# A change to a kernel

A Trainium2 kernel in Tile for eight cores. Each change is traced through the code before it is run; then its result is given, and at the end why.

## The reference

~~~python
import numpy as np
import jax
import jax.numpy as jnp
def _softmax(x, axis=-1):
    return jax.nn.softmax(x, axis=axis)
def _gelu(x):
    return jax.nn.gelu(x, approximate=True)
def _silu(x):
    return jax.nn.silu(x)
def _sigmoid(x):
    return jax.nn.sigmoid(x)
def _layernorm(x, axis=-1, eps=1e-05):
    m = jnp.mean(x, axis=axis, keepdims=True)
    v = jnp.var(x, axis=axis, keepdims=True)
    return (x - m) / jnp.sqrt(v + eps)
def _scatter_add(tgt, idx, src, axis=0):
    return tgt.at[idx].add(src)
def _segment_sum(src, seg, n):
    return jax.ops.segment_sum(src, seg, n)
kernel_name = 'mk_metaformer_d1_conv_nchw256_r4_142b62'
def setup_float32(seed: int=0):
    np.random.seed(seed)
    _w = jnp.asarray
    def _rec_inputs():
        import jax
        import jax.numpy as jnp
        _gk = jax.random.key(0)
        x = -0.0003929 + 0.9999 * jax.random.normal(jax.random.fold_in(_gk, 1), (16, 64, 32, 32), jnp.float32)
        return x
    x = _rec_inputs()
    def _L0_conv_setup():
        import jax, jax.numpy as jnp
        import numpy as np
        from jax import lax
        DN = ('NCHW', 'OHWI', 'NCHW')
        key = jax.random.key(0)
        k1, k2 = jax.random.split(key)
        N, C_IN, H, W, C_OUT, K = (16, 64, 32, 32, 64, 3)
        x = jax.random.normal(k1, (N, C_IN, H, W), dtype=jnp.float32)
        stdv = 1.0 / np.sqrt(C_IN * K * K)
        weight = jax.random.uniform(k2, (C_OUT, K, K, C_IN), dtype=jnp.float32, minval=-stdv, maxval=stdv)
        return {'x': x, 'weight': weight}
    _L0_conv_all = _L0_conv_setup()
    _L0_conv_in = {k: v for k, v in _L0_conv_all.items() if k in ('weight',)}
    del _L0_conv_all
    def _L0_ffn_setup():
        import math
        import jax, jax.numpy as jnp
        import numpy as np
        CAPACITY_FACTOR = 1.25
        TOP_K = 2
        LN_EPS = 1e-05
        def _layer_norm(x, gamma, beta):
            mu = jnp.mean(x, axis=-1, keepdims=True)
            var = jnp.var(x, axis=-1, keepdims=True)
            return (x - mu) * jax.lax.rsqrt(var + LN_EPS) * gamma + beta
        key = jax.random.key(0)
        ks = jax.random.split(key, 4)
        B, S, D, F, E = (8, 1024, 64, 128, 8)
        x = jax.random.normal(ks[0], (B, S, D), dtype=jnp.float32)
        Wr = jax.random.normal(ks[1], (D, E), dtype=jnp.float32) / np.sqrt(D)
        br = jnp.zeros((E,), jnp.float32)
        W1 = jax.random.normal(ks[2], (E, D, F), dtype=jnp.float32) / np.sqrt(D)
        b1 = jnp.zeros((E, F), jnp.float32)
        W2 = jax.random.normal(ks[3], (E, F, D), dtype=jnp.float32) / np.sqrt(F)
        b2 = jnp.zeros((E, D), jnp.float32)
        gamma = jnp.ones((D,), jnp.float32)
        beta = jnp.zeros((D,), jnp.float32)
        return {'x': x, 'Wr': Wr, 'br': br, 'W1': W1, 'b1': b1, 'W2': W2, 'b2': b2, 'gamma': gamma, 'beta': beta}
    _L0_ffn_all = _L0_ffn_setup()
    _L0_ffn_in = {k: v for k, v in _L0_ffn_all.items() if k in ('Wr', 'br', 'W1', 'b1', 'W2', 'b2', 'gamma', 'beta')}
    del _L0_ffn_all
    return {'x': x, 'L0_conv_weight': _L0_conv_in['weight'], 'L0_ffn_Wr': _L0_ffn_in['Wr'], 'L0_ffn_br': _L0_ffn_in['br'], 'L0_ffn_W1': _L0_ffn_in['W1'], 'L0_ffn_b1': _L0_ffn_in['b1'], 'L0_ffn_W2': _L0_ffn_in['W2'], 'L0_ffn_b2': _L0_ffn_in['b2'], 'L0_ffn_gamma': _L0_ffn_in['gamma'], 'L0_ffn_beta': _L0_ffn_in['beta']}
def reference_float32(x, L0_conv_weight, L0_ffn_Wr, L0_ffn_br, L0_ffn_W1, L0_ffn_b1, L0_ffn_W2, L0_ffn_b2, L0_ffn_gamma, L0_ffn_beta):
    import jax
    import jax.numpy as jnp
    def _L0_conv_ref(x, weight):
        import jax, jax.numpy as jnp
        import numpy as np
        from jax import lax
        DN = ('NCHW', 'OHWI', 'NCHW')
        xb = jnp.sign(x)
        wb = jnp.sign(weight)
        conv_sum = lax.conv_general_dilated(xb, wb, window_strides=(1, 1), padding=[(1, 1), (1, 1)], dimension_numbers=DN)
        xpad = jnp.pad(xb, ((0, 0), (0, 0), (0, 0), (1, 1)))
        xprod = xpad[..., :-2] * xpad[..., 1:-1] * xpad[..., 2:]
        wprod = jnp.prod(wb, axis=2)[:, :, None, :]
        conv_prod = lax.conv_general_dilated(xprod, wprod, window_strides=(1, 1), padding=[(1, 1), (0, 0)], dimension_numbers=DN)
        return 0.5 * (conv_sum - conv_prod)
    def _L0_ffn_ref(x, Wr, br, W1, b1, W2, b2, gamma, beta):
        import math
        import jax, jax.numpy as jnp
        import numpy as np
        CAPACITY_FACTOR = 1.25
        TOP_K = 2
        LN_EPS = 1e-05
        def _layer_norm(x, gamma, beta):
            mu = jnp.mean(x, axis=-1, keepdims=True)
            var = jnp.var(x, axis=-1, keepdims=True)
            return (x - mu) * jax.lax.rsqrt(var + LN_EPS) * gamma + beta
        B, S, D = x.shape
        E = Wr.shape[1]
        N = B * S
        K = TOP_K
        logits = jnp.mean(x, axis=1) @ Wr + br
        routing_weights = jax.nn.softmax(logits, axis=-1)
        capacity = float(math.ceil(N * CAPACITY_FACTOR / E))
        expected_loads = routing_weights.sum(axis=0) * (N / B)
        scale = jnp.where(expected_loads > capacity, capacity / expected_loads, 1.0)
        routing_weights = jax.nn.softmax(routing_weights * scale, axis=-1)
        rw_tok = jnp.broadcast_to(routing_weights[:, None, :], (B, S, E)).reshape(N, E)
        top_w, top_i = jax.lax.top_k(rw_tok, K)
        top_w = jax.nn.softmax(top_w, axis=-1)
        xf = x.reshape(N, D)
        h = jax.nn.gelu(jnp.einsum('nd,edf->enf', xf, W1) + b1[:, None, :], approximate=False)
        y = jnp.einsum('enf,efd->end', h, W2) + b2[:, None, :]
        w_dense = jnp.zeros((N, E), x.dtype).at[jnp.arange(N)[:, None], top_i].add(top_w)
        out = jnp.einsum('ne,end->nd', w_dense, y).reshape(B, S, D)
        out = _layer_norm(out + x, gamma, beta)
        return out
    def _gn(v, G=32, eps=1e-05):
        B_, C_, H_, W_ = v.shape
        g = v.reshape(B_, G, C_ // G, H_, W_)
        m = jnp.mean(g, axis=(2, 3, 4), keepdims=True)
        s = jnp.var(g, axis=(2, 3, 4), keepdims=True)
        return ((g - m) / jnp.sqrt(s + eps)).reshape(v.shape)
    def _ln_c(v, eps=1e-06):
        m = jnp.mean(v, axis=1, keepdims=True)
        s = jnp.var(v, axis=1, keepdims=True)
        return (v - m) / jnp.sqrt(s + eps)
    def _ln_t(v, eps=1e-05):
        m = jnp.mean(v, axis=-1, keepdims=True)
        s = jnp.var(v, axis=-1, keepdims=True)
        return (v - m) / jnp.sqrt(s + eps)
    def _to_tokens(v):
        B_, C_, H_, W_ = v.shape
        return v.reshape(B_, C_, H_ * W_).transpose(0, 2, 1)
    def _from_tokens(t, like):
        B_, C_, H_, W_ = like.shape
        return t.transpose(0, 2, 1).reshape(B_, C_, H_, W_)
    x = x + _L0_conv_ref(_ln_c(x), L0_conv_weight)
    t = _to_tokens(x)
    t = t + _L0_ffn_ref(_ln_t(t), L0_ffn_Wr, L0_ffn_br, L0_ffn_W1, L0_ffn_b1, L0_ffn_W2, L0_ffn_b2, L0_ffn_gamma, L0_ffn_beta)
    x = _from_tokens(t, x)
    return x
_drawn_inputs = setup_float32
def setup_float32(seed=0):
    import zlib
    import numpy as np
    out = dict(_drawn_inputs(seed))
    spreads = {'L0_ffn_br': (0.0, 0.1),
     'L0_ffn_b1': (0.0, 0.8),
     'L0_ffn_b2': (0.0, 0.8),
     'L0_ffn_gamma': (1.0, 0.6),
     'L0_ffn_beta': (0.0, 0.8)}
    factors = {'L0_ffn_Wr': 8.0}
    for name, (base, spread) in spreads.items():
        noise = np.random.default_rng([zlib.crc32(name.encode()), seed]).standard_normal(out[name].shape)
        drawn = base * np.exp(spread * noise) if base else spread * noise
        out[name] = jnp.asarray(drawn.astype(out[name].dtype))
    for name, factor in factors.items():
        out[name] = (out[name] * factor).astype(out[name].dtype)
    return out
def setup_inputs():
    return {k: jnp.asarray(v).astype(jnp.bfloat16) for k, v in setup_float32(0).items()}
def reference(**inputs):
    out = reference_float32(**{k: v.astype(jnp.float32) for k, v in inputs.items()})
    return jax.tree.map(lambda v: v.astype(jnp.bfloat16), out)
~~~

## The kernel

This version passes the check below.

~~~python
import concourse.bass as bass
import concourse.tile as tile
from concourse import mybir
from concourse.libnrt import PhysicalAddress, get_dma_mask_from_physical, logical_to_physical_core_id
F32 = mybir.dt.float32
BF = mybir.dt.bfloat16
I32 = mybir.dt.int32
U32 = mybir.dt.uint32
ACT = mybir.ActivationFunctionType
ALU = mybir.AluOpType
AX = mybir.AxisListType
ET = mybir.EngineType
GROUPS = [list(range(8))]
WARM = (19, 2, 3, 1)
FILL = 2
EPS_HI = 1.0013580322265625e-05
EPS_LO = 1e-5 - EPS_HI
PIECES = [(0, 0, 256), (0, 256, 256), (1, 0, 256), (1, 256, 256)]
def input_shard_spec():
    return {"x": (("core_a", "core_b", "hbm"), None, None, None)}
def kernel(tc, ins, outs):
    nc = tc.nc
    out = outs[0]
    V, S, P, G = nc.vector, nc.scalar, nc.tensor, nc.gpsimd
    x_d = ins["x"][:, :, :, :].rearrange("n c h w -> (n c) (h w)")
    with tc.sbuf_pool(name="sb", bufs=1) as sb, tc.psum_pool(name="ps", bufs=1) as ps, tc.manual_schedule():
        uid = [0]
        def T(shape, dt, name):
            return sb.tile(shape, dt, name=name, tag=name)
        def PB(shape, dt, bank):
            uid[0] += 1
            return ps.tile(shape, dt, name=f"ps{uid[0]}", tag=f"ps{uid[0]}", offset=2048 * bank)
        half = lambda h: slice(64 * h, 64 * h + 64)
        xs = T([128, 1024], BF, "xs")
        wraw = T([64, 9, 64], BF, "wraw")
        w1z = [T([128, 8, 128], BF, f"w1z{h}") for h in range(2)]
        wr = T([128, 16], BF, "wr")
        w2 = T([128, 8, 64], BF, "w2")
        b1r = T([8, 128], BF, "b1r")
        b2r = T([10, 64], BF, "b2r")
        br1 = T([1, 8], BF, "br1")
        rwall = T([16, 8], F32, "rwall")
        NP = len(PIECES)
        every = [T([128, 8, n], BF, f"every{k}") for k, (_, _, n) in enumerate(PIECES)]
        mine = [e[:, 0, :] for e in every]
        X0 = 17 * 32
        nc.scalar.dma_start(out=wraw[:], in_=ins["L0_conv_weight"][:, :, :, :].rearrange("o a b i -> o (a b) i"))
        nc.sync.dma_start(out=xs[:, 0:X0], in_=x_d[:, 0:X0])
        nc.sync.dma_start(out=xs[:, X0:1024], in_=x_d[:, X0:1024])
        S.preload_act_table_set("natural_log_exp_and_others")
        warm = T([128, 512], BF, "warm")
        V.memset(warm[:], 0.0)
        V.memset(wr[:], 0.0)
        for h in range(2):
            nc.sync.dma_start(out=wr[half(h), 8 * h:8 * h + 8], in_=ins["L0_ffn_Wr"][:, :])
        nc.sync.dma_start(out=br1[:], in_=ins["L0_ffn_br"][:].unsqueeze(0))
        nc.sync.dma_start(out=w2[:], in_=ins["L0_ffn_W2"][:, :, :].rearrange("e f d -> f e d"))
        nc.sync.dma_start(out=b2r[0:8], in_=ins["L0_ffn_b2"][:, :])
        nc.sync.dma_start(out=b2r[8:9], in_=ins["L0_ffn_gamma"][:].unsqueeze(0))
        nc.sync.dma_start(out=b2r[9:10], in_=ins["L0_ffn_beta"][:].unsqueeze(0))
        nc.sync.dma_start(out=b1r[:], in_=ins["L0_ffn_b1"][:, :])
        for h in range(2):
            nc.sync.dma_start(out=w1z[h][half(h)], in_=ins["L0_ffn_W1"][:, :, :].rearrange("e d f -> d e f"))
        with tc.collective(replica_groups=GROUPS, shared_outs=[rwall[:], *[e[:] for e in every]], sems=1 + 2 * NP) as cc:
            ident = T([128, 128], BF, "ident")
            G.memset(ident[:], 0.0)
            G.affine_select(out=ident[:], in_=ident[:], compare_op=ALU.not_equal, fill=1.0, base=0,
                            pattern=[[-1, 128]], channel_multiplier=1)
            cneg = T([128, 128], BF, "cneg")
            V.memset(cneg[:], 0.0)
            for h in range(2):
                V.memset(cneg[half(h), half(h)], -1.0 / 64)
            bones = T([128, 2], BF, "bones")
            V.memset(bones[:], 0.0)
            for h in range(2):
                V.memset(bones[half(h), h:h + 1], 1.0 / 64)
            onesb = T([1, 512], BF, "onesb")
            V.memset(onesb[:], 1.0)
            eps = T([2, 16], BF, "eps")
            V.memset(eps[:], EPS_LO)
            V.memset(eps[0:1], EPS_HI)
            ones2 = T([2, 128], BF, "ones2")
            V.memset(ones2[:], 1.0)
            capf = T([16, 128], F32, "capf")
            V.memset(capf[:], 1024.0 / 2560.0)
            cm = T([128, 128], BF, "cm")
            V.tensor_tensor(cm[:], cneg[:], ident[:], ALU.add)
            ci = T([64, 2, 2, 64], BF, "ci")
            for k in range(2):
                V.tensor_scalar(ci[:, k, 0], cm[:64, :64], 0.5 - k, None, ALU.mult)
                V.tensor_scalar(ci[:, k, 1], ident[:64, :64], 0.5 - k, None, ALU.mult)
            xb = T([128, 34, 34], BF, "xb")
            xp = T([128, 34, 32], BF, "xp")
            G.memset(xb[:, 0, :], 0.0)
            G.memset(xb[:, 33, :], 0.0)
            G.memset(xb[:, 1:33, 0:1], 0.0)
            G.memset(xb[:, 1:33, 33:34], 0.0)
            G.memset(xp[:, 0, :], 0.0)
            G.memset(xp[:, 33, :], 0.0)
            rr2 = T([128, 2, 18], BF, "rr2")
            G.memset(rr2[:], 0.0)
            G.tensor_scalar(wr[:], wr[:], 1.0 / 1024, None, ALU.mult)
            mask = T([2, 2, 8], F32, "mask")
            G.memset(mask[:], 0.5)
            G.affine_select(out=mask[:], in_=mask[:], compare_op=ALU.is_equal, fill=0.0, base=0,
                            pattern=[[-1, 2], [0, 8]], channel_multiplier=1)
            ones2f = T([2, 128], F32, "ones2f")
            G.memset(ones2f[:], 1.0)
            for h in range(2):
                G.memset(w1z[h][half(1 - h)], 0.0)
            b2d = T([10, 2, 64], BF, "b2d")
            for h in range(2):
                G.tensor_copy(b2d[:, h, :], b2r[:])
            w2a = T([128, 8, 32], F32, "w2a")
            G.tensor_tensor(w2a[:], w2[:, :, 0:32], w2[:, :, 32:64], ALU.add)
            n = 16
            while n:
                G.tensor_tensor(w2a[:, :, 0:n], w2a[:, :, 0:n], w2a[:, :, n:2 * n], ALU.add)
                n //= 2
            w2m = T([128, 8], F32, "w2m")
            G.tensor_scalar(w2m[:], w2a[:, :, 0], 1.0 / 64, None, ALU.mult)
            w2c = T([128, 8, 64], BF, "w2c")
            G.tensor_tensor(w2c[:], w2[:], w2m[:].unsqueeze(2).broadcast_to([128, 8, 64]), ALU.subtract)
            gamT = T([128, 1], F32, "gamT")
            gamf = gamT[:]
            wm_ps = PB([128, 512], F32, 7)
            def busy(n, dst, cols=128):
                for _ in range(n):
                    P.matmul(dst[:, 0:cols], warm[:, 0:128], warm[:, 0:cols], start=True, stop=True)
            busy(WARM[0], wm_ps)
            sg = T([64, 12, 64], BF, "sg")
            gp = T([64, 9, 64], BF, "gp")
            sgv = sg[:, 0:9].rearrange("o (a b) i -> o a b i", a=3)
            p1 = T([128, 32, 32], BF, "p1")
            c_ps = [PB([128, 16, 32], F32, 4 + k) for k in range(2)]
            cv = [c[:].rearrange("p a b -> p (a b)") for c in c_ps]
            P.matmul(cv[0], cm[:], xs[:, 0:512], start=True, stop=True)
            P.matmul(cv[1][:, 0:32], cm[:], xs[:, 512:X0], start=True, stop=True)
            busy(WARM[1], wm_ps)
            P.matmul(cv[1][:, 32:512], cm[:], xs[:, X0:1024], start=True, stop=True)
            busy(WARM[2], wm_ps)
            S.activation(sg[:, 0:3], wraw[:, 0:3], ACT.Sign)
            V.tensor_scalar(gp[:, 3:9], wraw[:, 3:9], 0.0, None, ALU.is_gt)
            V.scalar_tensor_tensor(sg[:, 3:9], wraw[:, 3:9], 0.0, gp[:, 3:9], ALU.is_lt, ALU.subtract)
            S.activation(xb[:, 1:17, 1:33], c_ps[0][:], ACT.Sign)
            S.activation(xb[:, 17:18, 1:33], c_ps[1][:, 0:1, :], ACT.Sign)
            V.tensor_tensor(sg[:, 9:12], sgv[:, :, 0], sgv[:, :, 1], ALU.mult)
            V.tensor_tensor(sg[:, 9:12], sg[:, 9:12], sgv[:, :, 2], ALU.mult)
            wtc_ps = [PB([128, 4, 64], F32, b) for b in range(3)]
            wtc = T([128, 12, 64], BF, "wtc")
            wtr = T([128, 12, 64], BF, "wtr")
            def wtrans(dst, which, t):
                for f in range(2):
                    P.matmul(dst[half(f)], sg[:, t], ci[:, 1 if 3 <= t <= 9 else 0, which], start=True, stop=True)
            for t in range(12):
                wtrans(wtc_ps[t // 4][:, t % 4], 0, t)
            for b in range(3):
                S.activation(wtc[:, 4 * b:4 * b + 4], wtc_ps[b][:], ACT.Copy)
            S.activation(xb[:, 18:33, 1:33], c_ps[1][:, 1:16, :], ACT.Sign)
            for a, b in ((0, 17), (17, 32)):
                V.tensor_tensor(p1[:, a:b, :], xb[:, a + 1:b + 1, 0:32], xb[:, a + 1:b + 1, 2:34], ALU.mult)
                V.tensor_tensor(xp[:, a + 1:b + 1, :], p1[:, a:b, :], xb[:, a + 1:b + 1, 1:33], ALU.mult)
            def conv(dst, w, center, q, taps, first=True):
                for t in taps:
                    for h in range(2):
                        for f in range(2):
                            r0 = 16 * q + 8 * f
                            if t == 0:
                                lhsT = center[half(h), half(h)]
                                rhs = xs[half(h), r0 * 32:r0 * 32 + 256].rearrange("p (a b) -> p a b", b=32)
                            elif t < 10:
                                kh, kw = divmod(t - 1, 3)
                                lhsT = w[half(h), t - 1, :]
                                rhs = xb[half(h), r0 + kh:r0 + kh + 8, kw:kw + 32]
                            else:
                                lhsT = w[half(h), t - 1, :]
                                rhs = xp[half(h), r0 + t - 10:r0 + t - 2, :]
                            P.matmul(dst[h][half(f)], lhsT, rhs, start=(first and t == 0), stop=(t == 12), skip_group_check=True)
            c2_ps = [[PB([128, 8, 32], F32, (6 if q == 0 else 4) + h) for h in range(2)] for q in range(2)]
            sm = PB([128, 512], F32, 3)
            v2_ps = [sm[:, 8 * q:8 * q + 8] for q in range(2)]
            g_ps = [PB([128, 64], F32, 6)[:]]
            lgt = PB([128, 24], F32, 7)
            rwb_ps = lgt[:, 0:16]
            ld_ps = lgt[:, 16:24]
            bw_ps = PB([128, 512], F32, 2)
            b_ps = bw_ps[:, 0:26]
            c2b = T([128, 2, 512], BF, "c2b")
            sq2 = T([128, 2, 512], BF, "sq2")
            lv = T([128, 2, 8], F32, "lv")
            gb = T([128, 2, 8, 8], BF, "gb")
            xt = T([128, 2, 512], BF, "xt")
            def add_eps(dst):
                P.matmul(dst, ones2[:], eps[:, 0:dst.shape[1]], start=True, stop=False, skip_group_check=True)
            def variance(dst, blocks):
                for j, b in enumerate(blocks):
                    P.matmul(dst[:, 2 * j:2 * j + 2], b, bones[:], start=False, stop=True, skip_group_check=True)
            def evac(q):
                src = [c2_ps[q][i][:].rearrange("p a b -> p (a b)") for i in range(2)]
                cs = slice(q * 256, q * 256 + 256)
                S.activation(sq2[:, 0, cs], src[0], ACT.Square)
                V.tensor_copy(c2b[:, 1, cs], src[1])
                S.activation(c2b[:, 0, cs], src[0], ACT.Copy)
                V.tensor_tensor(sq2[:, 1, cs], c2b[:, 1, cs], c2b[:, 1, cs], ALU.mult)
            def blocks(q):
                return [(h, q * 256 + b * 128) for h in range(2) for b in range(2)]
            def var2(q):
                variance(v2_ps[q], [sq2[:, h, c:c + 128] for h, c in blocks(q)])
            def rstd2(q):
                S.activation(rr2[:, q].rearrange("p (h c) -> p h c", h=2)[:, :, 0:8:2], lv[:, q].rearrange("p (h c) -> p h c", h=2), ACT.Exp, scale=-0.5)
            def router(q):
                for j, (h, c) in enumerate(blocks(q)):
                    P.matmul(g_ps[q][:, 16 * j:16 * j + 16], c2b[:, h, c:c + 128], wr[:], start=True, stop=True, skip_group_check=True)
                V.tensor_copy(gb[:, q].rearrange("p a b -> p (a b)"), g_ps[q])
            def logits(q):
                if q == 0:
                    P.matmul(lg_ps, onesb[:, 0:2], br1[:], start=True, stop=False, skip_group_check=True)
                for j in range(8):
                    h, b = divmod(j, 4)
                    c = 8 * h + 2 * b
                    P.matmul(lg_ps, rr2[:, q, c:c + 2], gb[:, q, j, :], start=False, stop=(q == 1 and j == 7), skip_group_check=True)
            b1T = T([128, 8], F32, "b1T")
            b2T = T([128, 8], BF, "b2T")
            b2c = T([128, 8], F32, "b2c")
            conv(c2_ps[0], wtc, cm, 0, range(13))
            evac(0)
            add_eps(sm[:, 0:16])
            conv(c2_ps[1], wtc, cm, 1, range(13))
            var2(0)
            evac(1)
            S.activation(lv[:, 0], v2_ps[0], ACT.Ln)
            rstd2(0)
            router(0)
            lg_ps = PB([2, 8], F32, 4)[:]
            g_ps.append(PB([128, 64], F32, 5)[:])
            wtr_ps = [PB([128, n, 64], F32, b) for n, b in ((8, 0), (4, 1))]
            for t in range(12):
                wtrans(wtr_ps[0][:, t] if t < 8 else wtr_ps[1][:, t - 8], 1, t)
            router(1)
            var2(1)
            S.activation(lv[:, 1], v2_ps[1], ACT.Ln)
            rstd2(1)
            logits(0)
            V.tensor_copy(wtr[:, 0:8], wtr_ps[0][:])
            S.activation(wtr[:, 8:12], wtr_ps[1][:], ACT.Copy)
            P.matmul(b_ps[:, 0:8], b1r[:], ident[:8, :8], start=True, stop=True, skip_group_check=True)
            P.matmul(b_ps[:, 8:18], b2d[:].rearrange("e h d -> e (h d)"), ident[:10, :10], start=True, stop=True, skip_group_check=True)
            S.activation(b1T[:], b_ps[:, 0:8], ACT.Copy)
            S.activation(b2T[:], b_ps[:, 8:16], ACT.Copy)
            S.activation(gamT[:], b_ps[:, 16:17], ACT.Copy)
            logits(1)
            x2_ps = [PB([128, 2, 8, 32], F32, h) for h in range(2)]
            x2v = [[x2_ps[h][:, q] for h in range(2)] for q in range(2)]
            m2 = T([2, 1], F32, "m2")
            e2 = T([2, 8], F32, "e2")
            s2 = T([2, 1], F32, "s2")
            q2 = T([2, 1], F32, "q2")
            rw2 = T([2, 8], F32, "rw2")
            V.tensor_reduce(m2[:], lg_ps, AX.X, ALU.max, negate=True)
            S.activation(e2[:], lg_ps, ACT.Exp, bias=m2[:], accum_out=s2[:])
            V.reciprocal(q2[:], s2[:])
            V.tensor_scalar(rw2[:], e2[:], q2[:], None, ALU.mult)
            inc = cc.remote_dma_broadcast_einops(rwall[:], rw2[:], remote_sem=cc.sems[0], repeat="R p f -> S (R p) f")
            rwd = T([2, 2, 8], F32, "rwd")
            V.tensor_tensor(rwd[:], mask[:], rw2[:].unsqueeze(1).broadcast_to([2, 2, 8]), ALU.mult)
            def bcast(dst, cols, idn):
                for i, c in enumerate(cols):
                    b, f = divmod(i, 2)
                    P.matmul(dst[half(f), b * 128:(b + 1) * 128], c.broadcast_to([128, 64]), idn[:], start=True, stop=True)
            conv(x2v[0], wtr, ident, 0, range(2))
            P.matmul(b_ps[:, 18:26], cm[:], b2T[:], start=True, stop=True, skip_group_check=True)
            S.activation(b2c[:], b_ps[:, 18:26], ACT.Copy)
            conv(x2v[0], wtr, ident, 0, range(2, 7))
            rb_ps = [PB([128, 512], F32, b) for b in (4, 5)]
            for h in range(2):
                bcast(rb_ps[h][:], [rr2[:, q, 9 * h + 2 * b:9 * h + 2 * b + 1] for q in range(2) for b in range(4)], ident)
                V.tensor_tensor(xt[:, h], c2b[:, h], rb_ps[h][:], ALU.mult)
            S.preload_act_table(ACT.Gelu)
            def add_beta(q):
                for h in range(2):
                    P.matmul(x2v[q][h].rearrange("p a b -> p (a b)"), b2d[:].rearrange("e h d -> e (h d)"),
                             ident[:10, 9:10].broadcast_to([10, 256]), start=False, stop=False, skip_group_check=True)
            add_beta(0)
            cc.wait_inc(cc.sems[0], inc, acquire=[rwall[:]])
            P.matmul(rwb_ps, ones2f[:], rwd[:].rearrange("p a b -> p (a b)"), start=True, stop=True, skip_group_check=True)
            P.matmul(ld_ps, capf[:], rwall[:], start=True, stop=True, skip_group_check=True)
            conv(x2v[0], wtr, ident, 0, range(7, 13))
            conv(x2v[1], wtr, ident, 1, range(2), False)
            rc = T([128, 8], F32, "rc")
            V.reciprocal(rc[:], ld_ps)
            z = T([128, 2, 8], F32, "z")
            V.scalar_tensor_tensor(z[:], rc[:].unsqueeze(1).broadcast_to([128, 2, 8]), 1.0, rwb_ps.rearrange("p (a b) -> p a b", a=2), ALU.min, ALU.mult)
            m8 = T([128, 2, 8], F32, "m8")
            ix = T([128, 2, 8], U32, "ix")
            regs = {}
            for h in range(2):
                V.max(m8[:, h], z[:, h])
            V.max_index(ix[:, 0], m8[:, 0], z[:, 0])
            V.max_index(ix[:, 1], m8[:, 1], z[:, 1])
            t8 = T([128, 2, 8], F32, "t8")
            for h in range(2):
                S.activation(t8[:, h], m8[:, h], ACT.Tanh, bias=m8[:, h, 0:1], scale=-1.0)
            x2b = T([128, NP, 256], BF, "x2b")
            def x2copy(k):
                S.activation(x2b[:, k], x2v[k % 2][k // 2].rearrange("p a b -> p (a b)"), ACT.Copy)
            def load_regs(h, engine):
                _, vals = nc.values_load_multi_w_load_instructions(
                    ix[0:1, h, 0:2], engines={engine}, min_val=0, max_val=7,
                    skip_runtime_bounds_check_because="max_index over 8 values gives 0..7")
                regs[engine, h] = vals
            load_regs(0, ET.DVE)
            load_regs(0, ET.Activation)
            load_regs(1, ET.Pool)
            x2copy(0)
            x2copy(2)
            nt = T([128, 2, 8], F32, "nt")
            rn = T([128, 2, 8], F32, "rn")
            e8 = T([128, 2, 8], F32, "e8")
            s8 = T([128, 2], F32, "s8")
            q8 = T([128, 2], F32, "q8")
            dp = T([128, 2], F32, "dp")
            th = T([128, 2], F32, "th")
            tw = T([128, 2, 2], F32, "tw")
            w2s = T([128, 2, 2, 64], BF, "w2s")
            b2s = T([128, 2], F32, "b2s")
            b2t = T([128, 2], F32, "b2t")
            b2u = T([128, 2], F32, "b2u")
            hb = [[T([128, 2, n], BF, f"hb{k}_{s}") for s in range(2)] for k, (_, _, n) in enumerate(PIECES)]
            sq3 = [T([128, n], BF, f"sqc{k}") for k, (_, _, n) in enumerate(PIECES)]
            u = [T([128, n], BF, f"u{k}") for k, (_, _, n) in enumerate(PIECES)]
            ny = T([128, NP, 8], F32, "ny")
            na = T([128, NP, 8], F32, "na")
            nw = T([128, NP, 8], F32, "nw")
            r3 = T([128, NP, 8], BF, "r3")
            yb = [PB([128, 512], F32, b) for b in (2, 3, 7, 2)]
            y_ps = [b[:, 0:256] for b in yb]
            rb = dict(enumerate(yb[:2]))
            r = {}
            h_ps = {}
            def mm1(k, s):
                h, c0, n = PIECES[k]
                h_ps[k, s] = PB([128, 2, 256], F32, (4, 5, 6)[(2 * k + s) % 3])
                for f in range(2):
                    P.matmul(h_ps[k, s][:, f, 0:n], w1z[f][:, bass.ds(regs[ET.PE, h][s], 1), :].rearrange("p a f -> p (a f)"),
                             xt[:, h, c0:c0 + n], start=True, stop=True)
            def gelu(k, s):
                h, c0, n = PIECES[k]
                S.activation(hb[k][s][:], h_ps[k, s][:, :, 0:n], ACT.Gelu, bias=b1T[:, bass.ds(regs[ET.Activation, h][s], 1)])
            def mm2i(k):
                h, c0, n = PIECES[k]
                P.matmul(y_ps[k], ident[:], xt[:, h, c0:c0 + n], start=True, stop=False, skip_group_check=True)
            def mm2(k, s):
                h, c0, n = PIECES[k]
                for f in range(2):
                    P.matmul(y_ps[k][half(f), :], w2s[:, h, s, :], hb[k][s][:, f, :], start=False, stop=(s == 1), skip_group_check=True)
            def bank3(k):
                if k == 2:
                    rb[k] = PB([128, 512], F32, 6)
                elif k == 3:
                    rb[k] = PB([128, 512], F32, 4)
                r[k] = rstd(k)
            def eps3(k):
                add_eps(rb[k][:, 256:260])
            def square(k):
                h, c0, n = PIECES[k]
                if k == 0:
                    V.tensor_tensor(sq3[k][:], u[k][:], u[k][:], ALU.mult)
                else:
                    S.activation(sq3[k][:], y_ps[k], ACT.Square, bias=b2s[:, h:h + 1])
            def var3(k):
                variance(rb[k][:, 256:264], [sq3[k][:, b:b + 128] for b in range(0, PIECES[k][2], 128)])
            def rstd(k):
                w = 2 * (PIECES[k][2] // 128)
                v, y, a, ww = rb[k][:, 256:256 + w], ny[:, k, 0:w], na[:, k, 0:w], nw[:, k, 0:w]
                steps = [
                    lambda: V.tensor_scalar(y.bitcast(I32), v.bitcast(I32), -0.5, float(0x5F1FFFF9), ALU.mult, ALU.add),
                    lambda: V.tensor_tensor(a, y, y, ALU.mult),
                    lambda: V.scalar_tensor_tensor(ww, a, -0.703952253, v, ALU.mult, ALU.mult),
                    lambda: V.scalar_tensor_tensor(r3[:, k, 0:w], ww, 0.703952253 * 2.38924456, y, ALU.add, ALU.mult),
                ]
                def run(n):
                    for _ in range(n):
                        steps.pop(0)()
                return run
            def bc3(k):
                bcast(rb[k][:, 256:512], [r3[:, k, j:j + 1] for j in range(4)], ident)
            lv3 = T([128, 4], F32, "lv3")
            def rstd_act(step):
                if step == 0:
                    S.preload_act_table_set("natural_log_exp_and_others")
                elif step == 1:
                    S.activation(lv3[:], rb[3][:, 256:260], ACT.Ln)
                else:
                    S.activation(r3[:, 3, 0:4], lv3[:], ACT.Exp, scale=-0.5)
            def evac3(k):
                h, c0, n = PIECES[k]
                if k == 0:
                    V.tensor_scalar(u[k][:], y_ps[k], b2s[:, h:h + 1], None, ALU.add)
                    return
                V.scalar_tensor_tensor(u[k][:], y_ps[k], b2s[:, h:h + 1], gamf.broadcast_to([128, n]), ALU.add, ALU.mult)
            def scale3(k):
                if k == 0:
                    V.scalar_tensor_tensor(u[k][:], u[k][:], gamf, rb[k][:, 256:512], ALU.mult, ALU.mult)
                else:
                    V.tensor_tensor(u[k][:], u[k][:], rb[k][:, 256:512], ALU.mult)
            def add3(k):
                h, c0, n = PIECES[k]
                V.tensor_tensor(mine[k], u[k][:], x2b[:, k], ALU.add)
            def weights(h):
                E, et = (V, ET.DVE) if h == 0 else (G, ET.Pool)
                for i in range(2):
                    E.tensor_scalar(w2s[:, h, i, :], w2c[:, bass.ds(regs[et, h][i], 1), :].rearrange("p a d -> p (a d)"),
                                    tw[:, h, i:i + 1], None, ALU.mult)
            def bias2(h):
                E, et = (V, ET.DVE) if h == 0 else (G, ET.Pool)
                for i, dst in enumerate((b2t, b2u)):
                    E.tensor_tensor(dst[:, h:h + 1], b2c[:, bass.ds(regs[et, h][i], 1)], tw[:, h, i:i + 1], ALU.mult)
                E.tensor_tensor(b2s[:, h:h + 1], b2t[:, h:h + 1], b2u[:, h:h + 1], ALU.add)
            for h in range(2):
                V.tensor_scalar(nt[:, h], t8[:, h], 1.0, None, ALU.add)
            for h in range(2):
                V.reciprocal(rn[:, h], nt[:, h])
            for h in range(2):
                V.tensor_tensor_reduce(e8[:, h], rn[:, h], rn[:, h], 1.0, -8.0, ALU.add, ALU.add, s8[:, h:h + 1])
            for h in range(2):
                V.reciprocal(q8[:, h:h + 1], s8[:, h:h + 1])
            for h in range(2):
                V.scalar_tensor_tensor(dp[:, h:h + 1], rn[:, h, 1:2], -1.0, q8[:, h:h + 1], ALU.add, ALU.mult)
            def top2(h):
                S.activation(th[:, h:h + 1], dp[:, h:h + 1], ACT.Tanh)
            def top2w(h):
                for i in range(2):
                    V.tensor_scalar(tw[:, h, i:i + 1], th[:, h:h + 1], i - 0.5, 0.5, ALU.mult, ALU.add)
            mm2i(2)
            mm2i(0)
            mm2i(1)
            load_regs(0, ET.PE)
            mm1(0, 0)
            mm1(0, 1)
            gelu(0, 0)
            mm1(1, 0)
            conv(x2v[1], wtr, ident, 1, range(2, 5), False)
            add_beta(1)
            top2(0)
            gelu(0, 1)
            conv(x2v[1], wtr, ident, 1, range(5, 9), False)
            top2w(0)
            weights(0)
            top2(1)
            mm1(1, 1)
            load_regs(1, ET.PE)
            gelu(1, 0)
            top2w(1)
            bias2(0)
            mm2(0, 0)
            mm2(0, 1)
            weights(1)
            load_regs(1, ET.Activation)
            gelu(1, 1)
            mm1(2, 0)
            evac3(0)
            mm2(1, 0)
            gelu(2, 0)
            mm2(1, 1)
            square(0)
            bias2(1)
            bank3(1)
            eps3(1)
            bank3(0)
            eps3(0)
            var3(0)
            mm1(2, 1)
            square(1)
            r[0](1)
            mm1(3, 0)
            r[0](1)
            gelu(2, 1)
            var3(1)
            mm1(3, 1)
            r[0](1)
            r[0](1)
            r[1](1)
            evac3(1)
            mm2(2, 0)
            gelu(3, 0)
            bc3(0)
            mm2(2, 1)
            r[1](1)
            scale3(0)
            conv(x2v[1], wtr, ident, 1, range(9, 13), False)
            square(2)
            r[1](1)
            add3(0)
            gelu(3, 1)
            bank3(2)
            eps3(2)
            mm2i(3)
            r[1](1)
            var3(2)
            bc3(1)
            r[2](1)
            x2copy(1)
            mm2(3, 0)
            r[2](1)
            mm2(3, 1)
            scale3(1)
            x2copy(3)
            bank3(3)
            eps3(3)
            square(3)
            r[2](1)
            add3(1)
            r[2](1)
            rstd_act(0)
            evac3(2)
            bc3(2)
            var3(3)
            scale3(2)
            add3(2)
            evac3(3)
            rstd_act(1)
            rstd_act(2)
            bc3(3)
            scale3(3)
            add3(3)
            od = out[:, :, :, :].rearrange("(r n) c (q f h) w -> n q f c r (h w)", r=8, q=2, f=2)
            for arm in tc.SwitchCoreId([ET.Pool, ET.SP], n=512):
                rank = arm.logical % 8
                root = logical_to_physical_core_id(arm.logical - rank, arm.node_id_4, trn_type="TRN2")
                pa = PhysicalAddress.from_phys(root)
                me = arm.pa.phys
                if rank:
                    for k in range(NP):
                        for f in range(2):
                            cc.remote_dma(every[k][half(f), rank, :], every[k][half(f), 0, :], remote_sem=cc.sems[1 + 2 * k + f],
                                          pid=pa.pnc, routing_id=pa.rid, dma_engine_mask=get_dma_mask_from_physical(me, root))
                else:
                    srcs = [logical_to_physical_core_id(arm.logical + j, arm.node_id_4, trn_type="TRN2") for j in range(1, 8)]
                    inc = sum(bin(get_dma_mask_from_physical(q, me)).count("1") for q in srcs)
                    def store(k, r0, r1, fs):
                        h, c0, n = PIECES[k]
                        for f in fs:
                            nc.sync.dma_start(out=od[h, c0 // 256, f, :, r0:r1, :], in_=every[k][half(f), r0:r1, :])
                    store(0, 0, 1, range(2))
                    for k in range(NP):
                        for f in range(2):
                            cc.wait_inc(cc.sems[1 + 2 * k + f], inc, acquire=[every[k][half(f), 1:8]])
                            store(k, 0 if k else 1, 8, [f])
~~~

## The check

Each version is built for the chip and then run in the instruction-level simulator with its race detector on. The run must end, and the outputs must be finite and agree with the reference within bounds. A version can fail by a data race, a semaphore race, a deadlock, NaN or inf, wrong values, a read of memory that it has not written, or a refusal by the build. The simulator fills memory that was never written with NaN and refuses most reads of bytes that still belong to an earlier tile. Tile gives a tile its slot at its first write; tiles of one tag take their slots in the order in which the code first writes them, while other ready work may be reordered; a deadlock over slots is found when the kernel is built.

## Change 1, to the kernel above

~~~diff
--- before.py
+++ after.py
@@ -76,10 +76,11 @@
                 V.memset(bones[half(h), h:h + 1], 1.0 / 64)
             onesb = T([1, 512], BF, "onesb")
             V.memset(onesb[:], 1.0)
-            eps = T([2, 16], BF, "eps")
-            V.memset(eps[:], EPS_LO)
+            eps = T([128, 16], BF, "eps")
+            V.memset(eps[:], 0.0)
+            V.memset(eps[0:2], EPS_LO)
             V.memset(eps[0:1], EPS_HI)
-            ones2 = T([2, 128], BF, "ones2")
+            ones2 = T([128, 128], BF, "ones2")
             V.memset(ones2[:], 1.0)
             capf = T([16, 128], F32, "capf")
             V.memset(capf[:], 1024.0 / 2560.0)
@@ -108,9 +109,10 @@
             G.memset(ones2f[:], 1.0)
             for h in range(2):
                 G.memset(w1z[h][half(1 - h)], 0.0)
-            b2d = T([10, 2, 64], BF, "b2d")
-            for h in range(2):
-                G.tensor_copy(b2d[:, h, :], b2r[:])
+            b2d = T([128, 2, 64], BF, "b2d")
+            G.memset(b2d[:], 0.0)
+            for h in range(2):
+                G.tensor_copy(b2d[:10, h, :], b2r[:])
             w2a = T([128, 8, 32], F32, "w2a")
             G.tensor_tensor(w2a[:], w2[:, :, 0:32], w2[:, :, 32:64], ALU.add)
             n = 16
@@ -244,7 +246,7 @@
             V.tensor_copy(wtr[:, 0:8], wtr_ps[0][:])
             S.activation(wtr[:, 8:12], wtr_ps[1][:], ACT.Copy)
             P.matmul(b_ps[:, 0:8], b1r[:], ident[:8, :8], start=True, stop=True, skip_group_check=True)
-            P.matmul(b_ps[:, 8:18], b2d[:].rearrange("e h d -> e (h d)"), ident[:10, :10], start=True, stop=True, skip_group_check=True)
+            P.matmul(b_ps[:, 8:18], b2d[:10].rearrange("e h d -> e (h d)"), ident[:10, :10], start=True, stop=True, skip_group_check=True)
             S.activation(b1T[:], b_ps[:, 0:8], ACT.Copy)
             S.activation(b2T[:], b_ps[:, 8:16], ACT.Copy)
             S.activation(gamT[:], b_ps[:, 16:17], ACT.Copy)
@@ -263,23 +265,24 @@
             inc = cc.remote_dma_broadcast_einops(rwall[:], rw2[:], remote_sem=cc.sems[0], repeat="R p f -> S (R p) f")
             rwd = T([2, 2, 8], F32, "rwd")
             V.tensor_tensor(rwd[:], mask[:], rw2[:].unsqueeze(1).broadcast_to([2, 2, 8]), ALU.mult)
-            def bcast(dst, cols, idn):
-                for i, c in enumerate(cols):
+            def bcast(dst, cols):
+                for i in range(cols.shape[1]):
                     b, f = divmod(i, 2)
-                    P.matmul(dst[half(f), b * 128:(b + 1) * 128], c.broadcast_to([128, 64]), idn[:], start=True, stop=True)
+                    P.matmul(dst[half(f), b * 128:(b + 1) * 128], cols[:, i:i + 1].broadcast_to([128, 64]), ident[:], start=True, stop=True)
             conv(x2v[0], wtr, ident, 0, range(2))
             P.matmul(b_ps[:, 18:26], cm[:], b2T[:], start=True, stop=True, skip_group_check=True)
             S.activation(b2c[:], b_ps[:, 18:26], ACT.Copy)
             conv(x2v[0], wtr, ident, 0, range(2, 7))
             rb_ps = [PB([128, 512], F32, b) for b in (4, 5)]
             for h in range(2):
-                bcast(rb_ps[h][:], [rr2[:, q, 9 * h + 2 * b:9 * h + 2 * b + 1] for q in range(2) for b in range(4)], ident)
+                for q in range(2):
+                    bcast(rb_ps[h][:, 256 * q:256 * q + 256], rr2[:, q, 9 * h:9 * h + 8:2])
                 V.tensor_tensor(xt[:, h], c2b[:, h], rb_ps[h][:], ALU.mult)
             S.preload_act_table(ACT.Gelu)
             def add_beta(q):
                 for h in range(2):
                     P.matmul(x2v[q][h].rearrange("p a b -> p (a b)"), b2d[:].rearrange("e h d -> e (h d)"),
-                             ident[:10, 9:10].broadcast_to([10, 256]), start=False, stop=False, skip_group_check=True)
+                             ident[:, 9:10].broadcast_to([128, 256]), start=False, stop=False, skip_group_check=True)
             add_beta(0)
             cc.wait_inc(cc.sems[0], inc, acquire=[rwall[:]])
             P.matmul(rwb_ps, ones2f[:], rwd[:].rearrange("p a b -> p (a b)"), start=True, stop=True, skip_group_check=True)
@@ -383,7 +386,7 @@
                         steps.pop(0)()
                 return run
             def bc3(k):
-                bcast(rb[k][:, 256:512], [r3[:, k, j:j + 1] for j in range(4)], ident)
+                bcast(rb[k][:, 256:512], r3[:, k, 0:4])
             lv3 = T([128, 4], F32, "lv3")
             def rstd_act(step):
                 if step == 0:
@@ -413,6 +416,10 @@
                                     tw[:, h, i:i + 1], None, ALU.mult)
             def bias2(h):
                 E, et = (V, ET.DVE) if h == 0 else (G, ET.Pool)
+                if h == 0:
+                    V.tensor_tensor(b2t[:, 0:1], b2c[:, bass.ds(regs[et, 0][0], 1)], tw[:, 0, 0:1], ALU.mult)
+                    V.scalar_tensor_tensor(b2s[:, 0:1], b2c[:, bass.ds(regs[et, 0][1], 1)], tw[:, 0, 1:2], b2t[:, 0:1], ALU.mult, ALU.add)
+                    return
                 for i, dst in enumerate((b2t, b2u)):
                     E.tensor_tensor(dst[:, h:h + 1], b2c[:, bass.ds(regs[et, h][i], 1)], tw[:, h, i:i + 1], ALU.mult)
                 E.tensor_tensor(b2s[:, h:h + 1], b2t[:, h:h + 1], b2u[:, h:h + 1], ALU.add)
@@ -440,7 +447,6 @@
             gelu(0, 0)
             mm1(1, 0)
             conv(x2v[1], wtr, ident, 1, range(2, 5), False)
-            add_beta(1)
             top2(0)
             gelu(0, 1)
             conv(x2v[1], wtr, ident, 1, range(5, 9), False)
~~~

### Trace

1. The diff, hunk by hunk.
 - `eps` grows from [2, 16] to [128, 16] with an extra zero memset; `ones2` grows from [2, 128] to [128, 128].
 - `b2d` grows from [10, 2, 64] to [128, 2, 64], gets `G.memset(b2d[:], 0.0)`, and the copies go to `b2d[:10, h, :]`.
 - The bias transpose into `b_ps[:, 8:18]` (bank 2) reads `b2d[:10]`.
 - `bcast` takes one access pattern of columns, and its identity becomes the fixed `ident`. The `rr2` caller runs once per q with a stepped slice, into banks 4 and 5.
 - `add_beta` contracts over 128 rows, using `ident[:, 9:10]`; its outputs are banks 0 and 1.
 - `bc3` passes `r3[:, k, 0:4]`.
 - `bias2(0)` becomes one multiply and one fused multiply-add on the vector engine.
 - The call `add_beta(1)` is deleted from the main sequence.

2. Epsilon operands. Do the extra 126 rows change the sum? `V.memset(eps[:], 0.0)` writes all rows first, `V.memset(eps[0:2], EPS_LO)` then sets rows 0 and 1, and `V.memset(eps[0:1], EPS_HI)` sets row 0. `ones2` is 1.0 everywhere. The product over 128 rows is EPS_HI + EPS_LO + 126 times 0, which is 1e-5 as before. `add_eps` uses `eps[:, 0:dst.shape[1]]`, with widths 16 and 4, both inside 16 columns. All starts are at partition 0. Every row is written before the matmul, so no NaN enters.

3. `b2d`. Rows 10 to 127 are zeroed by the memset, and rows 0 to 9 come from `b2r`, which three DMAs fill (0:8, 8:9, 9:10). The copies overwrite rows of the memset on the same queue, and the overlap is tracked by Tile as a write after write. The transpose takes `b2d[:10]`, a [10, 128] stationary operand, against `ident[:10, :10]`: the same values as before, landing in `b_ps` columns 8 to 17.

4. `add_beta` with 128 rows. Stationary is `b2d` as [128, 128], moving is `ident[:, 9:10].broadcast_to([128, 256])`. Column 9 of `ident` is 1 at row 9 only, so output partition (h d) receives `b2d[9, h, d]`, the beta value, in each of 256 columns. The rows 10 to 127 contribute 0 times 0. Equal to the old ten-row product, so this hunk keeps the value where the function is still called.

5. `bcast` for `rr2`. Old list: index i = 4q + b, column 9h + 2b, destination half i % 2 and columns 128 * (i // 2). New: for q, `rr2[:, q, 9 * h:9 * h + 8:2]` gives columns 0, 2, 4, 6 for h = 0 and 9, 11, 13, 15 for h = 1, four each. Trip q=0, i=0 goes to half 0, columns 0:128; trip q=0, i=3 goes to half 1, columns 128:256; trip q=1, i=3 goes to half 1, columns 256 + 128 = 384 to 512. The old i = 7 gave half 1 and 384:512. The maps agree. `rr2` was zeroed and then filled by `rstd2` at `[:, :, 0:8:2]` of two groups of nine, exactly those columns.

6. `bc3`. `r3[:, k, 0:4]` is [128, 4]; `cols.shape[1]` is 4, and i = 0..3 picks the same columns as the old list. The destination `rb[k][:, 256:512]` is 256 wide and i = 3 ends at column 256 of it. For k = 3, `rstd_act(2)` writes `r3[:, 3, 0:4]`; for the others the fourth step of `rstd` writes `r3[:, k, 0:w]` with w = 4. All read columns are written.

7. `bias2(0)`. Old: b2t = b2c[e0]*tw0, b2u = b2c[e1]*tw1, b2s = b2t + b2u. New: `scalar_tensor_tensor` computes (b2c[e1] * tw1) + b2t. Same sum. Could the read of `b2t` be stale? The Trainium skill's vector engine page warns that consecutive instructions do not make a read-after-write safe without a semaphore; the old code had the same shape of dependency and Tile records accesses to `b2t[:, 0:1]` and emits the wait. All operands are SBUF starting at partition 0, so no quadrant mismatch appears. The registers are loaded by `load_regs(0, ET.DVE)` earlier. `b2u[:, 0:1]` is now unwritten, but only the early-return branch handles h = 0, so nobody reads it.

8. The deleted `add_beta(1)`. Is beta for q = 1 supplied elsewhere? The remaining call is `add_beta(0)`, which loops over h and writes `x2v[0][h]`, that is `x2_ps[h][:, 0]`, 256 columns. `x2v[1][h]` is `x2_ps[h][:, 1]`, the other 256 columns of banks 0 and 1. The writers of `x2v[1]` are the `conv(x2v[1], wtr, ident, 1, ...)` calls: tap 0 adds `xs` through `ident`, taps 1 to 12 add the convolution. None uses beta.

9. Could beta come in later? `evac3` applies `b2s` and `gamf`; `scale3` multiplies; `add3` is `u[k] + x2b[:, k]`. `b2T` copies `b_ps[:, 8:16]`, the eight b2 columns, and `gamT` takes column 16; column 17, the beta column, is read by nobody. So beta reaches the output only through `x2b`. `x2copy(k)` takes `x2v[k % 2][k // 2]`, so k = 1 and k = 3 read the q = 1 halves without beta, while k = 0 and k = 2 have it.

10. Does the removal upset accumulation or ordering? The first matmul with `start` in banks 0 and 1 is tap 0 of `x2v[0]`; q = 1 is issued with `first=False`, so its tap 0 overwrites cleared bits and later taps add. The last write to `x2v[1]` is tap 12, before `x2copy(1)`. No wait or semaphore was tied to the deleted call alone, so the program runs to its end with finite data.

11. Size of the error. The reference adds `beta`, drawn as 0.8 times a standard normal per channel. Rows 16 to 31 of every image lose that value, an error of typically several tenths, on outputs whose own spread is a few units. Half of the output is affected in all 64 channels, well above bf16 rounding.

12. Weighing: steps 2 to 7 close as equivalent rewrites with legal operands and written bytes; step 8 is certain on every schedule and ends in finite but shifted values. The forecast is a run that ends without a race or refusal and then disagrees with the reference in the lower half of each image.

Verdict before the run: it gives wrong values (chance of passing: 3 in 100).

### Result

The version gave wrong values.

~~~text
AssertionError: relative error 4.099674e-02 > 2e-2
assert 0.04099674362088609 < 0.02
~~~

## Why change 1 failed

Another version passed the same check. Against the failing version (the hunks that bear on the fault; 2 others are left out):

~~~diff
--- before.py
+++ after.py
@@ -449,47 +449,48 @@
             conv(x2v[1], wtr, ident, 1, range(2, 5), False)
             top2(0)
             gelu(0, 1)
-            conv(x2v[1], wtr, ident, 1, range(5, 9), False)
             top2w(0)
-            weights(0)
-            top2(1)
             mm1(1, 1)
             load_regs(1, ET.PE)
+            weights(0)
+            add_beta(1)
             gelu(1, 0)
-            top2w(1)
             bias2(0)
+            mm1(2, 0)
+            top2(1)
             mm2(0, 0)
-            mm2(0, 1)
-            weights(1)
             load_regs(1, ET.Activation)
             gelu(1, 1)
-            mm1(2, 0)
+            mm2(0, 1)
+            top2w(1)
+            conv(x2v[1], wtr, ident, 1, range(5, 9), False)
             evac3(0)
+            weights(1)
+            gelu(2, 0)
+            square(0)
             mm2(1, 0)
-            gelu(2, 0)
             mm2(1, 1)
-            square(0)
-            bias2(1)
-            bank3(1)
-            eps3(1)
             bank3(0)
             eps3(0)
             var3(0)
             mm1(2, 1)
+            bias2(1)
             square(1)
             r[0](1)
-            mm1(3, 0)
+            mm1(3, 1)
             r[0](1)
             gelu(2, 1)
+            r[0](1)
+            bank3(1)
+            eps3(1)
             var3(1)
-            mm1(3, 1)
-            r[0](1)
+            mm1(3, 0)
             r[0](1)
             r[1](1)
             evac3(1)
+            bc3(0)
+            gelu(3, 0)
             mm2(2, 0)
-            gelu(3, 0)
-            bc3(0)
             mm2(2, 1)
             r[1](1)
             scale3(0)
~~~

The reference adds `beta` to every token, but the failing version does it for only half of them. `add_beta(q)` is the only code that adds beta: it accumulates row 9 of `b2d` into `x2v[q][h]`. Column 17 of bank 2, the transposed beta, is never copied out, so `b2s`, `gamf` and `scale3` carry none of it.

The change keeps `add_beta(0)` and deletes `add_beta(1)`. `x2copy(k)` reads `x2v[k % 2][k // 2]`, so pieces 1 and 3, image rows 16 to 31, go through `add3` without beta.

The size fits the message. Beta has a spread of 0.8, and over half of the output that is 0.8 × √0.5 ≈ 0.57 rms. The convolution term 0.5 × (sum of 576 signs − sum of 192 signs) has a spread near 0.5 × √768 ≈ 13.9. The ratio is about 0.041, and the message gives 0.040997 against 0.02. The norm behind "relative error" is not printed, so the fit is an estimate.

The repair puts `add_beta(1)` back, after `weights(0)` and before taps 5 to 8 of `x2v[1]`. This cures the sum; the surrounding reordering is not needed for it. A chip would be harmed too: the rule comes from the code, and the term is missing from the instruction stream.

The trace in hindsight. The forecast was right and by the right cause. Steps 8 and 9 decided it: the remaining call reaches only `x2v[0]`, and beta has no other road to `add3`.

Step 11 is false in "outputs whose own spread is a few units". The convolution alone spreads over about 13.9, which is why the error is 4.1 percent and only about twice the bound.

Step 10 is loose in "The first matmul with `start` in banks 0 and 1 is tap 0 of `x2v[0]`". The `wtrans` matmuls into `wtc_ps` and `wtr_ps` start in those banks earlier; tap 0 of `x2v[0]` is the first one into the `x2_ps` tiles, and the conclusion of the step holds.

The recounted numbers of steps 2, 5 and 6 hold: 126 zero rows; columns 0, 2, 4, 6 and 9, 11, 13, 15; w = 4. The printed hunk of the passing version does not touch the definitions of those widened operands, the stepped `bcast` or the fused `bias2(0)`; two hunks are not printed, so those closures rest on the reading of the code in the trace. Step 7's closure leans on dependency tracking by Tile, which the check did not fault.

To carry over. When a change rewrites a helper that adds a term per half or per piece and also touches its call sites, list every call after the change and follow each half to the output, looking for another line that could supply the term. Estimate the lost term against the true output spread before judging it against the bound.
